# A change to a kernel

A Trainium2 kernel in raw Bass. Each change is traced through the code before it is run; then its result is given, and at the end why.

## The inputs

From the reference program:

~~~python
kernel_name = 'mk_metaformer_d4_conv_nchw256_r4_2789e0'
~~~

The reference program's inputs, by name, type and shape:

~~~text
x: float32 [4, 64, 16, 16]
L0_conv_W: float32 [64, 64]
L0_conv_b: float32 [64]
L0_ffn_Wr: float32 [64, 8]
L0_ffn_br: float32 [8]
L0_ffn_W1: float32 [8, 64, 128]
L0_ffn_b1: float32 [8, 128]
L0_ffn_W2: float32 [8, 128, 64]
L0_ffn_b2: float32 [8, 64]
L0_ffn_gamma: float32 [64]
L0_ffn_beta: float32 [64]
L1_conv_w1: float32 [64, 64, 1, 1]
L1_conv_b1: float32 [64]
L1_conv_w3: float32 [64, 64, 3, 3]
L1_conv_b3: float32 [64]
L1_conv_w5: float32 [64, 64, 5, 5]
L1_conv_b5: float32 [64]
L1_conv_wq: float32 [32, 64, 1, 1]
L1_conv_bq: float32 [32]
L1_conv_wk: float32 [32, 64, 1, 1]
L1_conv_bk: float32 [32]
L1_conv_wv: float32 [64, 64, 1, 1]
L1_conv_bv: float32 [64]
L1_conv_sigma: float32 []
L1_conv_ca_w1: float32 [4, 64, 1, 1]
L1_conv_ca_w2: float32 [64, 4, 1, 1]
L1_conv_sa_w: float32 [1, 2, 7, 7]
L1_conv_tail_w: float32 [64, 128, 1, 1]
L1_conv_tail_b: float32 [64]
L1_ffn_Wg: float32 [64, 8]
L1_ffn_bg: float32 [8]
L1_ffn_W1: float32 [8, 64, 256]
L1_ffn_b1: float32 [8, 256]
L1_ffn_W2: float32 [8, 256, 64]
L1_ffn_b2: float32 [8, 64]
L2_conv_conv_w: float32 [64, 256]
L2_conv_gamma: float32 [64]
L2_conv_beta: float32 [64]
L2_ffn_gate_w: float32 [64, 8]
L2_ffn_gate_b: float32 [8]
L2_ffn_W1: float32 [8, 64, 128]
L2_ffn_b1: float32 [8, 128]
L2_ffn_W2: float32 [8, 128, 64]
L2_ffn_b2: float32 [8, 64]
L3_conv_Wk: float32 [64, 64]
L3_conv_bk: float32 [64]
L3_conv_Wq: float32 [64, 64]
L3_conv_bq: float32 [64]
L3_conv_Wv: float32 [64, 64]
L3_conv_bv: float32 [64]
L3_conv_Wr: float32 [64, 64]
L3_conv_br: float32 [64]
L3_conv_w_dw: float32 [64, 2]
L3_ffn_gate_w: float32 [64, 8]
L3_ffn_gate_b: float32 [8]
L3_ffn_W1: float32 [8, 64, 128]
L3_ffn_b1: float32 [8, 128]
L3_ffn_W2: float32 [8, 128, 64]
L3_ffn_b2: float32 [8, 64]
~~~

## The kernel

This version passes the check below. Parts that the changes do not touch are left out, as marked.

~~~python
import math
import numpy as np
import concourse.bass as bass
from concourse import mybir
from contextlib import ExitStack
BATCH, CH, SIDE = 4, 64, 16
PIX = SIDE * SIDE
HALVES, INNER = 2, BATCH // 2
PART = HALVES * CH
COLS = INNER * PIX
TILES = COLS // 128
EXPERTS, TOP_K = 8, 2
HIDDEN = [128, 256, 128, 128]
PAD_SIDE = SIDE + 4
TAPS = 25
LEVELS = 3
LN_EPS = [1e-6, 1e-5, 1e-5, 1e-6, 1e-5, 1e-6, 1e-5, 1e-6, 1e-5]
def pack_plan():
    plan = {
        "first": [("center", 128), ("average", 128), ("eps6", 1), ("eps5", 1), ("minus_one", 1), ("one", 1)],
        "l0": [("identity", 128), ("W", 128), ("b_row", 64), ("router", 16), ("router_b", 8), ("e_b1", 8),
               ("e_b2", 8), ("gamma", 1), ("beta", 1), ("rank", 64)],
# ... lines 23 to 39 left out
def metaformer(nc, a):
    F32, F16, BF16 = mybir.dt.float32, mybir.dt.float16, mybir.dt.bfloat16
    ALU, ACT, AX = mybir.AluOpType, mybir.ActivationFunctionType, mybir.AxisListType.X
    mm, tr = nc.tensor.matmul, nc.tensor.transpose
    act = nc.scalar.activation
    V, G = nc.vector, nc.gpsimd
    SPANS, WIDTHS = pack_plan()
    with ExitStack() as ctx:
        def sb(name, shape, dt=F32):
            return ctx.enter_context(nc.sbuf_tensor(name, shape, dt))
        def sem(name):
            return ctx.enter_context(nc.semaphore(name))
        both = [ctx.enter_context(nc.psum_tensor(f"banks{2 * i}{2 * i + 1}", [128, 1024], F32)) for i in range(2)]
        bank = [both[i // 2][:, (i % 2) * 512:(i % 2 + 1) * 512] for i in range(4)]
        bank += [ctx.enter_context(nc.psum_tensor(f"bank{i}", [128, 512], F32)) for i in range(4, 8)]
# ... lines 55 to 84 left out
        def P(p, name):
            o, w = SPANS[p][name]
            return pack[p][:, o:o + w]
        def chunk(t, j):
            return t[:, j * PIX:(j + 1) * PIX]
        def tile(t, i):
            return t[:, i * 128:(i + 1) * 128]
# ... lines 92 to 104 left out
        S = {n: sem(n) for n in names}
        block = ctx.enter_context(nc.Block())
        @block.sync
        def _(sp):
            sp.dma_start(x_in[:, :], a["x"]).then_inc(S["x_loaded"], 16)
            sp.dma_start(pack["l0"][:, :], a["pack_l0"]).then_inc(S["l0_loaded"], 16)
            sp.dma_start(stage[0][:, :], a["w1_0"]).then_inc(S["w1_loaded0"], 16)
            sp.dma_start(w2[0][:, :], a["w2_0"]).then_inc(S["w2_loaded0"], 16)
            sp.dma_start(conv5[:, :], a["conv5"]).then_inc(S["conv_loaded"], 16)
            sp.dma_start(conv3[:, :], a["conv3"]).then_inc(S["conv_loaded"], 16)
            sp.dma_start(conv1[:, :], a["conv1"]).then_inc(S["conv_loaded"], 16)
            sp.dma_start(stage[1][:, :], a["w1_1"]).then_inc(S["w1_loaded1"], 16)
            sp.dma_start(w2[1][:, :], a["w2_1"]).then_inc(S["w2_loaded1"], 16)
            sp.dma_start(toeplitz[:, :], a["toeplitz"]).then_inc(S["toeplitz_loaded"], 16)
            sp.dma_start(pack["l2"][:, :], a["pack_l2"]).then_inc(S["l2_loaded"], 16)
            sp.dma_start(gauss[:, :], a["gauss"]).then_inc(S["gauss_loaded"], 16)
            for l in (2, 3):
                sp.dma_start(stage[l][:, :], a[f"w1_{l}"]).then_inc(S[f"w1_loaded{l}"], 16)
                sp.dma_start(w2[l][:, :], a[f"w2_{l}"]).then_inc(S[f"w2_loaded{l}"], 16)
            sp.dma_start(pack["l3"][:, :], a["pack_l3"]).then_inc(S["l3_loaded"], 16)
            for j in range(INNER):
                sp.wait_ge(S["x_ready"], 2 * 8 + j + 1 - 2)
                sp.dma_start(a["out"][:, j * PIX:(j + 1) * PIX], chunk(x[8], j)).then_inc(S["out_stored"], 16)
            sp.wait_ge(S["out_stored"], 32)
        mixer = [sb(f"mixer{i}", [128, COLS]) for i in range(6)]
        rs2, qnorm, lognorm, rnorm, unit, t_rows = mixer
        O, QK, gated, cbam, ao_n, nonlocal_ = mixer
# ... lines 132 to 150 left out
        R = [sb(f"R{h}", [96, COLS]) for h in range(2)]
        L = [sb(f"L{h}", [96, COLS]) for h in range(2)]
# ... lines 153 to 168 left out
        Z = sb("Z", [128, 8])
# ... lines 170 to 173 left out
        y_sb = spare
        tok = dict(zip("v l1 l2 ek e0 e1 e2 value".split(), spare))
        qs = sb("qs", [128, 24])
        ctx_bd = sb("ctx_bd", [128, 256])
# ... lines 178 to 183 left out
        SETUP = 10
        NE = EXPERTS
        def grid(ap):
            return ap.rearrange("p (y x) -> p y x", x=SIDE)
        pads = [padded[h][:, :].rearrange("p (b y x) -> p b y x", b=INNER, y=PAD_SIDE) for h in range(2)]
        def spread_to(ap, n):
            g = ap.shape[1]
            return ap.unsqueeze(2).broadcast_to([ap.shape[0], g, n])
        def repeat(ap, n):
            return ap.unsqueeze(1).broadcast_to([ap.shape[0], n, ap.shape[1]])
        def g8(ap):
            return ap.rearrange("p (g e) -> p g e", e=8)
        class Steps:
            def __init__(self, eng, name):
                self.eng, self.sem, self.n = eng, S[name], 0
            def mark(self, ins):
                ins.then_inc(self.sem, 1)
                self.n += 1
                return self.n
            def link(self, ins):
                self.mark(ins)
                self.eng.wait_ge(self.sem, self.n)
        def x_count(k, j):
            return 2 * (k - 1) + j + 1
        fc_of = [h // 128 for h in HIDDEN]
        unit_base = [sum(NE * fc_of[i] for i in range(l)) for l in range(4)]
        LN_FFN = [1, 4, 6, 8]
        TRANSPOSE_AT = 3
        L0_SHARE = 1
        SUM_ON_POOL = 5
        NORM_TAIL = [8, 7, 0, 7, 7, 7, 7, 7, 7]
        conv_ps, qk_ps, gate_ps = (bank[0], bank[2]), (bank[1], bank[6]), (bank[3], bank[2])
        @block.tensor
        def _(pe):
            def busy(n, out):
                cols = out.shape[-1]
                for _ in range(n):
                    mm(out, idle_work[:, 0:128], idle_work[:, 0:cols], start=True, stop=True)
            def norm(k, src, ready):
                for j in range(INNER):
                    ready(j)
                    mm(bank[4 + j][:, 0:PIX], P("first", "center"), chunk(src, j), start=True, stop=True)\
                        .then_inc(S["ln_centered"], 1)
                for j in range(INNER):
                    pe.wait_ge(S["ln_squared"], 2 * k + j + 1)
                    mm(bank[6 + j][:, 0:PIX], P("first", "average"), chunk(squares, j), start=True, stop=True)\
                        .then_inc(S["ln_variance"], 1)
                busy(NORM_TAIL[k], bank[0][:, :])
            def x_ready(k):
                return lambda j: pe.wait_ge(S["x_ready"], x_count(k, j))
            def experts(l, k):
                fc, base = fc_of[l], unit_base[l]
                if l:
                    pe.wait_ge(S["ln_out"], 2 * k + 2)
                    pe.wait_ge(S[f"l{l}_loaded"], 16)
                    for i in range(TILES):
                        last = mm(bank[7][:, i * 16:(i + 1) * 16], tile(normed[k], i), P(f"l{l}", "router"),
                                  start=True, stop=True)
                    last.then_inc(S["route_logits"], 1)
                busy(1, bank[0][:, :])
                pe.wait_ge(S[f"w1_split{l}"], 2)
                pe.wait_ge(S[f"w2_loaded{l}"], 16)
                units = NE * fc
                def wide_at(e):
                    return max(TRANSPOSE_AT + 1 + e // 2, fc * (e - 1) + 1)
                def wide(e):
                    if e == 0:
                        pe.wait_ge(S["route_rows"], l)
                    if e >= 2:
                        pe.wait_ge(S["moe_term"], (NE - 1) * (l - 1) + e - 1)
                    mm(bank[6 + e % 2][:, :], select[0:48, e * 128:(e + 1) * 128], rows[0:48, :],
                       start=True, stop=True).then_inc(S["moe_wide"], 1)
                def wides(u, after_down):
                    for e in range(NE if l else 0):
                        if wide_at(e) == u and (fc > 1 or e == NE - 1) == after_down:
                            wide(e)
                def down(v):
                    e, f = divmod(v, fc)
                    pe.wait_ge(S["moe_gelu"], base + v + 1)
                    if f == 0 and e >= 2:
                        pe.wait_ge(S["moe_y_sb"], (NE - 1) * l + e - 1)
                    for h in range(HALVES):
                        last = mm(bank[4 + e % 2][64 * h:64 * h + 64, :],
                                  w2[l][:, (f * NE + e) * CH:(f * NE + e + 1) * CH],
                                  hidden[v % 3][:, h * 512:(h + 1) * 512], start=f == 0, stop=f == fc - 1)
                    last.then_inc(S["moe_y"], 1)
                for u in range(units):
# ... lines 271 to 274 left out
                    for h in range(HALVES):
                        out = both[u % 2][:, h * 512:(h + 1) * 512]
                        if u == 0:
                            pe.wait_ge(S["split_lo"], 4 * l + 2 * h + 2)
                            pe.wait_ge(S["split_hi"], 4 * l + 2 * h + 2)
                        mm(out, w1_hi[l][:, at:at + 128], split_x[h][:, :], start=True, stop=False)
                        last = mm(out, w1_lo[l][:, at:at + 128], split_x[h][:, :], start=False, stop=True)
                    last.then_inc(S["moe_hidden"], 1)
                    wides(u, False)
                    if u:
                        down(u - 1)
                    wides(u, True)
                    if l and u == TRANSPOSE_AT:
                        pe.wait_ge(S["route_parts"], l)
# ... lines 289 to 292 left out
                down(units - 1)
                busy(6 if l == 1 else 11, bank[0][:, :])
            pe.wait_ge(S["idle_work_zero"], 1)
            busy(11, bank[0][:, :])
            pe.wait_ge(S["first_loaded"], 16)
            norm(0, x[0], lambda j: pe.wait_ge(S["x_loaded"], 16))
            pe.wait_ge(S["l0_loaded"], 16)
            pe.wait_ge(S["ln_out"], 2)
# ... lines 301 to 324 left out
            for j in range(INNER):
                last = mm(bank[7][:, 16 * j:16 * j + 16], usum_wide[:, j * 128:(j + 1) * 128], P("l0", "router"),
                          start=True, stop=True)
            last.then_inc(S["route_logits0"], 1)
            experts(0, 1)
            norm(2, total, lambda j: pe.wait_ge(S["l0_term"], 2 * (NE - L0_SHARE) + j + 1))
            norm(3, x[2], x_ready(2))
            busy(2, bank[0][:, :])
            image = lambda ap: ap.rearrange("p (y x) -> p y x", x=SIDE)
            def queries_keys(j):
                pe.wait_ge(S["l1_loaded"], 16)
                pe.wait_ge(S["conv_out"], j + 1)
                for h in range(HALVES):
                    last = mm(qk_ps[j][64 * h:64 * h + 64, 0:PIX], P("l1", f"qk{h}"), chunk(O, j), start=True, stop=True)
                last.then_inc(S["qk_done"], 1)
            def channel_hidden(j):
                pe.wait_ge(S["ca_in"], j + 1)
                pe.wait_ge(S["ca_top"], j + 1)
                mm(gate_ps[j][0:8, 0:2], P("l1", "ca1"), stats[:, 2 * j:2 * j + 2], start=True, stop=True)\
                    .then_inc(S["ca_h"], 1)
            def channel_gates(j):
                pe.wait_ge(S["small_loaded"], 64)
                pe.wait_ge(S["ca_r"], j + 1)
                mm(gate_ps[j][:, 0:1], ca2[0:8, :], ca_in[:, j:j + 1], start=True, stop=True).then_inc(S["ca_s"], 1)
            def values(j):
                pe.wait_ge(*((S["v_rows"], j) if j else (S["qk_sb"], 1)))
                for i in (2 * j, 2 * j + 1):
                    last = mm(tile(bank[1], i), tile(O, i), P("l1", "wv"), start=True, stop=True)
                last.then_inc(S["v_rows_ps"], 1)
            def distances(j):
                pe.wait_ge(S["qk_lin"], 4 * j + 4)
                pe.wait_ge(S["qk_sq"], 4 * j + 4)
                pe.wait_ge(S["pool_setup"], SETUP)
                for h in range(HALVES):
                    for m in range(2):
                        at = j * PIX + m * 128
                        last = mm(bank[4 + 2 * j + h][:, m * PIX:(m + 1) * PIX], L[h][0:96, at:at + 128],
                                  R[h][0:96, j * PIX:(j + 1) * PIX], start=True, stop=True)
                    last.then_inc(S["dist"], 1)
            def gated_tokens(j):
                pe.wait_ge(S["gated_c"], j + 1)
                for m in range(2):
                    last = tr(tile(gate_ps[j], m), tile(gated, 2 * j + m), P("l0", "identity"))
                last.then_inc(S["c_tok"], 1)
            def spatial_gates(j):
                pe.wait_ge(S["toeplitz_loaded"], 16)
                pe.wait_ge(S["sa_in"], 2 * j + 2)
                for c in range(2):
                    for n in range(2):
                        at = 8 * j + 4 * c + 2 * n
                        last = mm(gate_ps[j][0:2, 0:PIX], sa_feat[:, at:at + 2],
                                  toeplitz[:, (2 * c + n) * PIX:(2 * c + n + 1) * PIX],
                                  start=c + n == 0, stop=c + n == 2)
                last.then_inc(S["sa_ps"], 1)
            def spatial_map(j):
                pe.wait_ge(S["sa_map"], j + 1)
                mm(gate_ps[j][:, 0:PIX], to_half[:, :], sa[:, 4 * PIX * j + 3 * PIX:4 * PIX * (j + 1)],
                   start=True, stop=True).then_inc(S["sa_bc"], 1)
            def attend(j):
                pe.wait_ge(S["v_rows"], j + 1)
                pe.wait_ge(S["attn"], 2 * j + 2)
                for r in range(4):
                    for m in range(2):
                        for h in range(HALVES):
                            i = 2 * j + h
                            at = i * 512 + m * PIX + r
                            last = mm(bank[j][64 * h:64 * h + 64, r * 65:(r + 1) * 65],
                                      attn[:, at:at + 4 * 63 + 1:4],
                                      v_rows[:, (2 * (2 * j + m) + h) * 65:(2 * (2 * j + m) + h + 1) * 65],
                                      start=m == 0, stop=m == 1)
                last.then_inc(S["ao_ps"], 1)
            pe.wait_ge(S["conv_split"], 2)
            pe.wait_ge(S["borders_zero"], 2)
            for j in range(INNER):
                pe.wait_ge(S["v_hi"], 2 * j + 2)
                pe.wait_ge(S["v_lo"], 2 * j + 2)
                for t in range(TAPS):
                    if j == 1:
                        if t == 3:
                            queries_keys(0)
                        if t == 5:
                            channel_hidden(0)
                        if t == 7:
                            channel_gates(0)
                        if t == 9:
                            values(0)
                        if t == 13:
                            gated_tokens(0)
                            distances(0)
                        if t == 17:
                            spatial_gates(0)
                    dy, dx = divmod(t, 5)
                    for n, w in enumerate((conv_hi, conv_lo)):
                        for h in range(HALVES):
                            last = mm(image(conv_ps[j][64 * h:64 * h + 64, 0:PIX]), w[:, t * CH:(t + 1) * CH],
                                      pads[h][:, j, dy:dy + SIDE, dx:dx + SIDE],
                                      start=t == 0 and n == 0, stop=t == TAPS - 1 and n == 1)
                last.then_inc(S["conv_done"], 1)
            queries_keys(1)
            channel_hidden(1)
            attend(0)
            channel_gates(1)
            spatial_map(0)
            values(1)
            gated_tokens(1)
            distances(1)
            spatial_gates(1)
            attend(1)
            spatial_map(1)
            for j in range(INNER):
                pe.wait_ge(S["cbam_done"], j + 1)
                mm(gate_ps[j][:, 0:PIX], P("l1", "tail0"), chunk(cbam, j), start=True, stop=False)
                pe.wait_ge(S["nonlocal_in"], j + 1)
                mm(gate_ps[j][:, 0:PIX], P("l1", "tail1"), chunk(nonlocal_, j), start=False, stop=True)\
                    .then_inc(S["tail"], 1)
            norm(4, x[3], x_ready(3))
            experts(1, 4)
            norm(5, x[4], x_ready(4))
            pe.wait_ge(S["l2_loaded"], 16)
            pe.wait_ge(S["ln_out"], 12)
            mm(bank[0][:, :], P("l2", "w0"), normed[5][:, :], start=True, stop=True).then_inc(S["w0_ps"], 1)
            pe.wait_ge(S["haar"], 3)
            for i in range(3):
                last = mm(bank[1][:, 0:128], P("l2", f"w{i + 1}"), detail[:, i * 128:(i + 1) * 128],
                          start=i == 0, stop=i == 2)
            last.then_inc(S["z_ps"], 1)
            busy(18, bank[3][:, :])
            pe.wait_ge(S["bn_stats"], 1)
            mm(bank[2][:, 0:2], P("l2", "pair_mean"), bn[:, 6:8], start=True, stop=True).then_inc(S["bn_ps"], 1)
            busy(14, bank[3][:, :])
            norm(6, x[5], x_ready(5))
            experts(2, 6)
            norm(7, x[6], x_ready(6))
            U = normed[7]
            pe.wait_ge(S["l3_loaded"], 16)
            pe.wait_ge(S["gauss_loaded"], 16)
            pe.wait_ge(S["ln_out"], 16)
            for i in range(TILES):
                last = tr(tile(bank[3], i), tile(U, i), P("l0", "identity"))
            last.then_inc(S["vtok_ps"], 1)
            mm(bank[0][:, :], P("l3", "wk"), U[:, :], start=True, stop=True).then_inc(S["k_ps"], 1)
            pe.wait_ge(S["vtok"], 1)
            for j in range(INNER):
# ... lines 468 to 471 left out
            for i in range(TILES):
                last = mm(tile(bank[1], i), tile(U, i), P("l3", "wq"), start=True, stop=True)
            last.then_inc(S["q_ps"], 1)
            def to_tokens(b, src):
                for i in range(TILES):
                    last = tr(tile(bank[b], i), tile(src, i), P("l0", "identity"))
                last.then_inc(S["tok_ps"], 1)
            pe.wait_ge(S["e_key"], 2)
            to_tokens(0, ekey)
            for i in range(TILES):
                last = mm(tile(bank[2], i), tile(U, i), P("l3", "wv"), start=True, stop=True)
            last.then_inc(S["v3_ps"], 1)
            pe.wait_ge(S["e_lev"], 2)
# ... lines 485 to 501 left out
            for j in range(INNER):
                for v, (en, ln) in enumerate((("e0", "v"), ("e1", "l1"), ("e2", "l2"))):
                    for n in range(2):
                        for h in range(HALVES):
# ... lines 506 to 528 left out
        def _(sc):
            sc.dma_start(pack["first"][:, :], a["pack_first"]).then_inc(S["first_loaded"], 16)
            nc.scalar.preload_act_table_set("natural_log_exp_and_others")
            st = Steps(sc, "act_chain")
            def norm(k):
                eps = P("first", "eps6" if LN_EPS[k] == 1e-6 else "eps5")
                for j in range(INNER):
                    sc.wait_ge(S["ln_centered"], 2 * k + j + 1)
                    act(chunk(squares, j), bank[4 + j][:, 0:PIX], ACT.Square).then_inc(S["ln_squared"], 1)
                for j in range(INNER):
                    sc.wait_ge(S["ln_variance"], 2 * k + j + 1)
                    st.link(act(chunk(log_var, j), bank[6 + j][:, 0:PIX], ACT.Ln, bias=eps))
                    act(chunk(rstd, j), chunk(log_var, j), ACT.Exp, scale=-0.5).then_inc(S["ln_rstd"], 1)
            def split(k, l):
                for h in range(HALVES):
                    for j in range(INNER):
                        if h == 0:
                            sc.wait_ge(S["ln_out"], 2 * k + j + 1)
                        act(chunk(split_x[h], j)[64 * h:64 * h + 64, :], chunk(normed[k], j)[64 * h:64 * h + 64, :],
                            ACT.Copy).then_inc(S["split_hi"], 1)
                nc.scalar.preload_act_table_set("gelu_and_others")
            def tanh_half(out, in_):
                return act(out, in_, ACT.Tanh, scale=0.5)
            def experts(l, between):
                fc, base = fc_of[l], unit_base[l]
                between(-1)
                for u in range(NE * fc):
                    e, f = divmod(u, fc)
                    sc.wait_ge(S["moe_hidden"], base + u + 1)
                    if u >= 3:
                        sc.wait_ge(S["moe_y"], base + u - 2)
                    act(hidden[u % 3][:, :], both[u % 2][:, :], ACT.Gelu,
                        bias=P(f"l{l}", "e_b1")[:, e * fc + f:e * fc + f + 1]).then_inc(S["moe_gelu"], 1)
                    between(u)
                    if u and u % fc == 0:
                        e = u // fc - 1
                        sc.wait_ge(S["moe_y"], base + u)
                        act(y_sb[e], bank[4 + e % 2][:, :], ACT.Identity, bias=P(f"l{l}", "e_b2")[:, e:e + 1])\
                            .then_inc(S["moe_y_sb"], 1)
                if l:
                    sc.wait_ge(S["moe_wide"], NE * l)
                    act(last_wide[:, :], bank[7][:, :], ACT.Copy).then_inc(S["last_wide"], 1)
                nc.scalar.preload_act_table_set("natural_log_exp_and_others")
            def route_exp(l):
                def step(u):
                    if u < 0:
                        sc.wait_ge(S["route_shift"], l)
                        tanh_half(rt["exp"][:, :], rt["shifted"][:, :]).then_inc(S["route_exp"], 1)
                return step
# ... lines 578 to 590 left out
            def image_routing(u):
                if u in (-1, 2, 3):
                    n = (-1, 2, 3).index(u)
                    sc.wait_ge(S["l0_exp_in"], n + 1)
                    a_in, a_out = (("shifted", "prob"), ("shifted2", "prob2"), ("shifted3", "exp3"))[n]
                    tanh_half(l0[a_out][:, :], l0[a_in][:, :]).then_inc(S["l0_exp"], 1)
# ... lines 597 to 605 left out
            def similarities(j):
                sc.wait_ge(S["neg_scale"], 1)
                marks = []
                for i in (2 * j, 2 * j + 1):
                    sc.wait_ge(S["dist"], i + 1)
                    cut = slice(i * 512, (i + 1) * 512)
                    marks.append(st.mark(act(simil[:, cut], bank[4 + i][:, :], ACT.Exp, scale=neg_scale[:, 0:1])))
                for i in (2 * j, 2 * j + 1):
                    cut = slice(i * 512, (i + 1) * 512)
                    sc.wait_ge(st.sem, marks[i - 2 * j])
                    act(attn[:, cut], simil[:, cut], ACT.Exp, bias=P("first", "minus_one")).then_inc(S["attn"], 1)
            def gate_pixels(j):
                part = [sa[:, (4 * j + n) * PIX:(4 * j + n + 1) * PIX] for n in range(4)]
                sc.wait_ge(S["sa_cl"], j + 1)
                st.link(act(part[1], part[0], ACT.Exp, scale=-1.0))
                st.link(act(part[2], part[1], ACT.Ln, bias=P("first", "one")[0:2, :]))
                act(part[3], part[2], ACT.Exp, scale=-1.0).then_inc(S["sa_map"], 1)
            for j in range(INNER):
# ... lines 624 to 626 left out
                sc.wait_ge(S["qk_done"], j + 1)
                act(chunk(QK, j), qk_ps[j][:, 0:PIX], ACT.Identity, bias=P("l1", "qk_b")).then_inc(S["qk_sb"], 1)
                sc.wait_ge(S["qk_sb"], j + 1)
                for h in range(HALVES):
# ... lines 631 to 688 left out
        def _(ve):
            st = Steps(ve, "dve_chain")
            TT, TS, STT = V.tensor_tensor, V.tensor_scalar, V.scalar_tensor_tensor
            def rmax(out, in_):
                return V.tensor_reduce(out, in_, AX, ALU.max)
            def rsum(out, in_):
                return V.tensor_reduce(out, in_, AX, ALU.add)
            def norm(k):
                for j in range(INNER):
                    ve.wait_ge(S["ln_rstd"], 2 * k + j + 1)
                    TT(chunk(normed[k], j), bank[4 + j][:, 0:PIX], chunk(rstd, j), ALU.mult).then_inc(S["ln_out"], 1)
            def split(k, l):
                for h in range(HALVES):
                    for j in range(INNER):
                        ve.wait_ge(S["split_hi"], 4 * l + 2 * h + j + 1)
                        here, other = slice(64 * h, 64 * h + 64), slice(64 - 64 * h, 128 - 64 * h)
                        TT(chunk(split_x[h], j)[other, :], chunk(normed[k], j)[here, :], chunk(split_x[h], j)[here, :],
                           ALU.subtract).then_inc(S["split_lo"], 1)
            def first_of(values, peak, n, rank, out):
                c = lambda name: rt[name][:, 0:n]
                s = lambda name: rs_[name][:, 0:n // 8]
                st.link(TT(g8(c("eq")), g8(values), spread_to(peak, 8), ALU.is_equal))
                st.link(TT(c("r"), c("eq"), rank[:, 0:n], ALU.mult))
                st.link(rmax(s("at"), g8(c("r"))))
                st.link(TT(g8(out), g8(c("r")), spread_to(s("at"), 8), ALU.is_equal))
            def without_first(values, n):
                st.link(STT(rt["rest"][:, 0:n], rt["oh1"][:, 0:n], -3e38, values, ALU.mult, ALU.add))
                st.link(rmax(rs_["peak2"][:, 0:n // 8], g8(rt["rest"][:, 0:n])))
            def exp_of(t, n):
                st.link(TS(rt["less"][:, 0:n], t, -1.0, 1.0, ALU.mult, ALU.add))
                st.link(V.reciprocal(rt["inverse"][:, 0:n], rt["less"][:, 0:n]))
                st.link(STT(t, t, 1.0, rt["inverse"][:, 0:n], ALU.add, ALU.mult))
            def route(l):
                p = f"l{l}"
                ve.wait_ge(S["route_logits"], l)
                st.link(TT(g8(rt["logit"][:, :]), g8(bank[7][:, 0:64]), repeat(P(p, "router_b"), 8), ALU.add))
                st.link(rmax(rs_["peak"][:, :], g8(rt["logit"][:, :])))
                TT(g8(rt["shifted"][:, :]), g8(rt["logit"][:, :]), spread_to(rs_["peak"][:, :], 8), ALU.subtract)\
                    .then_inc(S["route_shift"], 1)
                ve.wait_ge(S["route_shift"], l)
                rank, oh1, oh2, rest = P("l0", "rank"), rt["oh1"][:, :], rt["oh2"][:, :], rt["rest"][:, :]
                first_of(rt["logit"][:, :], rs_["peak"][:, :], 64, rank, oh1)
                without_first(rt["logit"][:, :], 64)
                t, less, inverse = (rt[name][:, :] for name in ("exp", "less", "inverse"))
                ve.wait_ge(S["route_exp"], l)
                st.mark(TS(less, t, -1.0, 1.0, ALU.mult, ALU.add))
                st.link(TT(g8(rt["eq"][:, :]), g8(rest), spread_to(rs_["peak2"][:, :], 8), ALU.is_equal))
                st.mark(V.reciprocal(inverse, less))
                st.link(TT(rt["r"][:, :], rt["eq"][:, :], rank[:, :], ALU.mult))
                st.mark(STT(t, t, 1.0, inverse, ALU.add, ALU.mult))
                st.link(rmax(rs_["at"][:, :], g8(rt["r"][:, :])))
                if l > 1:
                    st.mark(rsum(rs_["sum"][:, :], g8(t)))
                st.link(TT(g8(oh2), g8(rt["r"][:, :]), spread_to(rs_["at"][:, :], 8), ALU.is_equal))
                if l > 1:
                    st.mark(V.reciprocal(rs_["inv"][:, :], rs_["sum"][:, :]))
                st.link(TT(rt["mask"][:, :], oh1, oh2, ALU.add))
                st.link(TT(rt["picked"][:, :], rt["mask"][:, :], rt["exp"][:, :], ALU.mult))
                if l == 1:
                    st.link(rsum(rs_["sum"][:, :], g8(rt["picked"][:, :])))
                    st.link(V.reciprocal(rs_["inv"][:, :], rs_["sum"][:, :]))
                st.link(TT(g8(rt["weight"][:, :]), g8(rt["picked"][:, :]), spread_to(rs_["inv"][:, :], 8), ALU.mult))
                part = [parts[:, :].rearrange("p (g a e) -> p g a e", a=3, e=8)[:, :, n, :] for n in range(3)]
                st.link(V.tensor_copy(part[0], g8(rt["weight"][:, :])))
                st.link(TT(g8(rt["rem"][:, :]), g8(rt["weight"][:, :]), part[0], ALU.subtract))
                st.link(V.tensor_copy(part[1], g8(rt["rem"][:, :])))
                TT(part[2], g8(rt["rem"][:, :]), part[1], ALU.subtract).then_inc(S["route_parts"], 1)
                ve.wait_ge(S["route_transposed"], l)
                V.tensor_copy(rows[:, :], bank[7][0:48, :].bitcast(BF16)[:, 0:COLS]).then_inc(S["route_rows"], 1)
            def experts(l):
                base, k, terms = unit_base[l] + NE * fc_of[l], NE * (l - 1), (NE - 1) * l
                for e in range(NE - 1):
                    ve.wait_ge(S["moe_wide"], k + e + 1)
                    ve.wait_ge(S["moe_y_sb"], (NE - 1) * l + e + 1)
                    if e >= 3 and e != SUM_ON_POOL:
                        ve.wait_ge(S["moe_total"], SUM_ON_POOL * (l - 1) + e - 2)
                    out = rest if e == SUM_ON_POOL else term[e % 3]
                    TT(out[:, :], y_sb[e], bank[6 + e % 2][:, :], ALU.mult).then_inc(S["moe_term"], 1)
                ve.wait_ge(S["moe_total"], SUM_ON_POOL * l)
                ve.wait_ge(S["moe_term"], terms - 1)
                st.link(TT(rest[:, :], rest[:, :], total[:, :], ALU.add))
                ve.wait_ge(S["moe_term"], terms)
                st.mark(TT(rest[:, :], rest[:, :], term[(NE - 2) % 3][:, :], ALU.add))
                ve.wait_ge(S["last_wide"], l)
                ve.wait_ge(S["moe_y"], base)
                for j in range(INNER):
                    st.mark(STT(chunk(term[1], j), chunk(bank[4 + (NE - 1) % 2], j), P(f"l{l}", "e_b2")[:, NE - 1:NE],
                                chunk(last_wide, j), ALU.add, ALU.mult))
                for j in range(INNER):
                    ve.wait_ge(st.sem, st.n - 1 + j)
                    TT(chunk(x[2 * l + 2], j), chunk(term[1], j), chunk(rest, j), ALU.add).then_inc(S["x_ready"], 1)
            V.memset(idle_work[:, :], 0.0).then_inc(S["idle_work_zero"], 1)
            ve.wait_ge(S["w1_loaded0"], 16)
# ... lines 782 to 801 left out
            for j in range(INNER):
                ve.wait_ge(S["l0_mixed"], j + 1)
                TT(chunk(x[1], j), bank[5 + j][:, 0:PIX], chunk(x[0], j), ALU.add).then_inc(S["x_ready"], 1)
            for j in range(INNER):
                ve.wait_ge(S["ln_rstd"], 2 * 1 + j + 1)
# ... lines 807 to 879 left out
            for j in range(INNER):
                ve.wait_ge(S["l0_term"], 2 * (NE - L0_SHARE) + j - 1)
                STT(chunk(total, j), chunk(total, j), l0_b2s[:, j:j + 1], chunk(term[0], j), ALU.add, ALU.add)\
                    .then_inc(S["l0_term"], 1)
            norm(2)
            ve.wait_ge(S["l0_x1b"], 1)
            for j in range(INNER):
                ve.wait_ge(S["ln_out"], 2 * 2 + j + 1)
                STT(chunk(x[2], j), chunk(normed[2], j), P("l0", "gamma"), chunk(x1_beta, j), ALU.mult, ALU.add)\
                    .then_inc(S["x_ready"], 1)
            norm(3)
            ve.wait_ge(S["borders_zero"], 2)
            for j in range(INNER):
# ... lines 893 to 897 left out
            ve.wait_ge(S["l1_loaded"], 16)
            st.link(TS(neg_scale[:, :], P("l1", "sigma"), P("l1", "sigma"), -2.0, ALU.mult, ALU.mult))
            V.reciprocal(neg_scale[:, :], neg_scale[:, :]).then_inc(S["neg_scale"], 1)
            def gate_channels(j):
                mean, top = stats[:, 2 * j:2 * j + 1], stats[:, 2 * j + 1:2 * j + 2]
                gate = [ca[:, 4 * j + n:4 * j + n + 1] for n in range(4)]
                ve.wait_ge(S["conv_out"], j + 1)
                rmax(top, chunk(O, j)).then_inc(S["ca_top"], 1)
                TS(mean, mean, 1.0 / PIX, None, ALU.mult).then_inc(S["ca_in"], 1)
                ve.wait_ge(S["ca_h"], j + 1)
                relu = ca_relu[:, 2 * j:2 * j + 2]
                st.link(TS(relu, gate_ps[j][0:8, 0:2], 0.0, None, ALU.max))
                TT(ca_in[:, j:j + 1], relu[:, 0:1], relu[:, 1:2], ALU.add).then_inc(S["ca_r"], 1)
                ve.wait_ge(S["qk_sb"], j + 1)
                for h in range(HALVES):
                    V.tensor_copy(chunk(R[h], j)[0:32, :], chunk(QK, j)[64 * h:64 * h + 32, :]).then_inc(S["qk_lin"], 1)
                    TS(chunk(L[h], j)[0:32, :], chunk(QK, j)[64 * h + 32:64 * h + 64, :], -2.0, None, ALU.mult)\
                        .then_inc(S["qk_lin"], 1)
                    if h == 0:
                        ve.wait_ge(S["ca_s"], j + 1)
                        TS(gate[0], gate_ps[j][:, 0:1], -80.0, None, ALU.max).then_inc(S["ca_cl"], 1)
                ve.wait_ge(S["ca_e"], j + 1)
                st.link(TS(gate[2], gate[1], 1.0, None, ALU.add))
                st.link(V.reciprocal(gate[3], gate[2]))
                TS(chunk(gated, j), chunk(O, j), gate[3], None, ALU.mult).then_inc(S["gated_c"], 1)
            def value_rows(j):
                ve.wait_ge(S["v_rows_ps"], j + 1)
                TT(v_rows[:, 4 * 65 * j:4 * 65 * (j + 1)].rearrange("p (g c) -> p g c", c=65)[:, :, 0:64],
                   chunk(bank[1], j).rearrange("p (g c) -> p g c", c=64), repeat(P("l1", "bv_row"), 4), ALU.add)\
                    .then_inc(S["v_rows"], 1)
            def token_features(j):
                ve.wait_ge(S["c_tok"], j + 1)
                by_group = gate_ps[j][:, 0:PIX].rearrange("p (g c) -> p g c", c=64)
                summed = st.mark(rsum(sa_feat[:, 8 * j:8 * j + 4], by_group))
                rmax(sa_feat[:, 8 * j + 4:8 * j + 8], by_group).then_inc(S["sa_in"], 1)
                ve.wait_ge(st.sem, summed)
                TS(sa_feat[:, 8 * j:8 * j + 4], sa_feat[:, 8 * j:8 * j + 4], 1.0 / CH, None, ALU.mult)\
                    .then_inc(S["sa_in"], 1)
            def gate_logits(j):
                ve.wait_ge(S["sa_ps"], j + 1)
                TS(sa[:, 4 * PIX * j:4 * PIX * j + PIX], gate_ps[j][0:2, 0:PIX], -80.0, None, ALU.max)\
                    .then_inc(S["sa_cl"], 1)
            def gate_both(j):
                ve.wait_ge(S["sa_bc"], j + 1)
                TT(chunk(cbam, j), gate_ps[j][:, 0:PIX], chunk(gated, j), ALU.mult).then_inc(S["cbam_done"], 1)
            def normalise(j):
                ve.wait_ge(S["ao_ps"], j + 1)
                got = bank[j][:, 0:4 * 65].rearrange("p (r c) -> p r c", c=65)
                iz = inv_z[:, 4 * j:4 * j + 4]
                st.link(V.reciprocal(iz.unsqueeze(2), got[:, :, 64:65]))
                st.link(TT(chunk(ao_n, j).rearrange("p (r c) -> p r c", c=64), got[:, :, 0:64], spread_to(iz, 64),
                           ALU.mult))
                TT(chunk(nonlocal_, j), chunk(ao_n, j), chunk(O, j), ALU.add).then_inc(S["nonlocal_in"], 1)
            gate_channels(0)
            value_rows(0)
            token_features(0)
            gate_logits(0)
            gate_channels(1)
            value_rows(1)
            token_features(1)
            gate_both(0)
            normalise(0)
            gate_logits(1)
            gate_both(1)
            normalise(1)
            for j in range(INNER):
                ve.wait_ge(S["tail"], j + 1)
                STT(chunk(x[3], j), gate_ps[j][:, 0:PIX], P("l1", "tail_b"), chunk(x[2], j), ALU.add, ALU.add)\
                    .then_inc(S["x_ready"], 1)
            norm(4)
            split(4, 1)
            route(1)
            experts(1)
            norm(5)
            ve.wait_ge(S["ln_out"], 12)
            duo = normed[5][:, :].rearrange("p (y t x) -> p y t x", t=2, x=SIDE)
            sm = row_sum[:, :].rearrange("p (y x t) -> p y x t", x=8, t=2)
            df = row_dif[:, :].rearrange("p (y x t) -> p y x t", x=8, t=2)
            det = [detail[:, n * 128:(n + 1) * 128].rearrange("p (y x) -> p y x", x=8) for n in range(3)]
            m1 = st.mark(TT(row_dif[:, :].rearrange("p (y x) -> p y x", x=16), duo[:, :, 0, :], duo[:, :, 1, :], ALU.subtract))
            m2 = st.mark(TT(row_sum[:, :].rearrange("p (y x) -> p y x", x=16), duo[:, :, 0, :], duo[:, :, 1, :], ALU.add))
            ve.wait_ge(st.sem, m1)
            TT(det[0], df[:, :, :, 0], df[:, :, :, 1], ALU.add).then_inc(S["haar"], 1)
            TT(det[2], df[:, :, :, 0], df[:, :, :, 1], ALU.subtract).then_inc(S["haar"], 1)
            ve.wait_ge(st.sem, m2)
            TT(det[1], sm[:, :, :, 0], sm[:, :, :, 1], ALU.subtract).then_inc(S["haar"], 1)
            ve.wait_ge(S["z_ps"], 1)
            zp = zpad[:, :].rearrange("p (y x) -> p y x", x=10)
            st.link(TS(zp[:, :, 1:9], bank[1][:, 0:128].rearrange("p (y x) -> p y x", x=8), 1.0 / 32, None, ALU.mult))
            st.mark(V.tensor_copy(zp[:, :, 0:1], zp[:, :, 1:2]))
            st.link(V.tensor_copy(zp[:, :, 9:10], zp[:, :, 8:9]))
            hp = hpad[:, :].rearrange("p (b y x) -> p b y x", b=2, y=10)
            for b in range(2):
                r = slice(8 * b, 8 * b + 8)
                st.mark(STT(hp[:, b, 1:9, 0::2], zp[:, r, 1:9], 3.0, zp[:, r, 0:8], ALU.mult, ALU.add))
                st.mark(STT(hp[:, b, 1:9, 1::2], zp[:, r, 1:9], 3.0, zp[:, r, 2:10], ALU.mult, ALU.add))
            ve.wait_ge(st.sem, st.n)
            st.mark(V.tensor_copy(hp[:, :, 0, :], hp[:, :, 1, :]))
            st.link(V.tensor_copy(hp[:, :, 9, :], hp[:, :, 8, :]))
            for b in range(2):
                up = chunk(upsampled, b).rearrange("p (y t x) -> p y t x", t=2, x=SIDE)
                st.mark(STT(up[:, :, 0, :], hp[:, b, 1:9, :], 3.0, hp[:, b, 0:8, :], ALU.mult, ALU.add))
                st.mark(STT(up[:, :, 1, :], hp[:, b, 1:9, :], 3.0, hp[:, b, 2:10, :], ALU.mult, ALU.add))
            ve.wait_ge(st.sem, st.n)
            ve.wait_ge(S["w0_ps"], 1)
# ... lines 1003 to 1008 left out
            st.link(TT(bn[:, 10:11], bn[:, 6:7], bn[:, 8:9], ALU.subtract))
            STT(bn[:, 11:12], bn[:, 10:11], bn[:, 10:11], bn[:, 9:10], ALU.mult, ALU.add).then_inc(S["bn_var"], 1)
            st.link(TS(bn[:, 15:16], bn[:, 8:9], -1.0, None, ALU.mult))
            ve.wait_ge(S["l2_loaded"], 16)
            ve.wait_ge(S["bn_rstd"], 1)
            TT(bn[:, 14:15], bn[:, 13:14], P("l2", "gamma"), ALU.mult).then_inc(S["bn_ab"], 1)
            ve.wait_ge(S["bn_ab"], 1)
            STT(bn[:, 16:17], bn[:, 15:16], bn[:, 14:15], P("l2", "beta"), ALU.mult, ALU.add).then_inc(S["bn_ab"], 1)
            for j in range(INNER):
                ve.wait_ge(S["bn_out"], j + 1)
                TT(chunk(x[5], j), chunk(bn_relu, j), chunk(x[4], j), ALU.add).then_inc(S["x_ready"], 1)
            norm(6)
            split(6, 2)
            route(2)
            experts(2)
            norm(7)
            pairs = lambda t: t.rearrange("p (b n) -> p b n", b=INNER)
            pk = lambda c: peak[:, c:c + 3 * (INNER - 1) + 1:3]
            ve.wait_ge(S["ln_out"], 16)
            st.link(rmax(pk(2), pairs(normed[7][:, :])))
            TS(fbias[:, 2:2 + 4:3], pk(2), -1.0, None, ALU.mult).then_inc(S["field_bias"], 1)
            ve.wait_ge(S["l3_loaded"], 16)
            ve.wait_ge(S["k_ps"], 1)
            st.link(rmax(peak[:, 0:2], pairs(bank[0][:, :])))
            st.link(TS(peak[:, 0:2], peak[:, 0:2], P("l3", "bk"), None, ALU.add))
            STT(fbias[:, 0:2], peak[:, 0:2], -1.0, P("l3", "bk").broadcast_to([128, 2]), ALU.mult, ALU.add)\
                .then_inc(S["field_bias"], 1)
            for j in range(INNER):
# ... lines 1037 to 1091 left out
            for j in range(INNER):
                ve.wait_ge(S["final_ps"], j + 1)
                STT(chunk(x[7], j), bank[1 + j][:, 0:PIX], bias_out[:, 0:1], chunk(x[6], j), ALU.add, ALU.add)\
                    .then_inc(S["x_ready"], 1)
            norm(8)
            split(8, 3)
# ... lines 1098 to 1100 left out
        def _(po):
            po.dma_start(pack["l1"][:, :], a["pack_l1"]).then_inc(S["l1_loaded"], 16)
            po.dma_start(select[:, :], a["select"]).then_inc(S["small_loaded"], 16)
            po.dma_start(ident16[:, :], a["identity16"]).then_inc(S["small_loaded"], 16)
# ... lines 1105 to 1116 left out
            po.wait_ge(S["l1_loaded"], 16)
            G.tensor_tensor(sig2[:, :], P("l1", "cb1"), P("l1", "cb3"), ALU.add).then_inc(S["pool_chain"], 1)
            po.wait_ge(S["pool_chain"], 1)
            setup.link(G.tensor_tensor(conv_b[:, :], sig2[:, :], P("l1", "cb5"), ALU.add))
# ... lines 1121 to 1132 left out
            po.wait_ge(S["l0_loaded"], 16)
            po.wait_ge(S["x_ready"], 2)
            G.tensor_scalar(x1_beta[:, :], x[1][:, :], P("l0", "beta"), None, ALU.add).then_inc(S["l0_x1b"], 1)
            def split_weights(l):
                po.wait_ge(S[f"w1_loaded{l}"], 16)
                G.tensor_copy(w1_hi[l][:, :], stage[l][:, :]).then_inc(S[f"w1_split{l}"], 1)
                po.wait_ge(S[f"w1_split{l}"], 1)
                G.tensor_tensor(w1_lo[l][:, :], stage[l][:, :], w1_hi[l][:, :], ALU.subtract)\
                    .then_inc(S[f"w1_split{l}"], 1)
# ... lines 1142 to 1158 left out
            def accumulate(l):
                before = SUM_ON_POOL * (l - 1)
                for e in range(SUM_ON_POOL):
                    if e:
                        po.wait_ge(S["moe_total"], before + e)
                    po.wait_ge(S["moe_term"], (NE - 1) * (l - 1) + e + 1)
                    G.tensor_tensor(total[:, :], (total if e else x[2 * l + 1])[:, :], term[e % 3][:, :], ALU.add)\
                        .then_inc(S["moe_total"], 1)
# ... lines 1167 to 1177 left out
def _stacked_rows(m):
    return np.concatenate([m, m], axis=0)
def _both_halves(m):
    r, c = m.shape
    out = np.zeros((2 * r, 2 * c), m.dtype)
    out[:r, :c] = m
    out[r:, c:] = m
    return out
def _column(v):
    return _stacked_rows(v.reshape(-1, 1))
def _row(v):
    return np.tile(v.reshape(1, -1), (128, 1))
# ... lines 1190 to 1208 left out
    both = np.concatenate([m.T for m in maps], axis=1).astype(np.float32)
    return both.reshape(2, 128, 2 * PIX).transpose(1, 0, 2).reshape(128, -1)
def kernel(**inputs):
# ... lines 1212 to 1218 left out
    halves = np.tile(np.eye(64, dtype=np.float32), (2, 2)) * np.float32(0.5)
# ... lines 1220 to 1222 left out
    vals["l0"] = {"identity": eye, "W": _both_halves(v["L0_conv_W"].T), "b_row": _row(v["L0_conv_b"]),
                  "router": _both_halves(v["L0_ffn_Wr"]), "router_b": _row(v["L0_ffn_br"]),
                  "gamma": _column(v["L0_ffn_gamma"]), "beta": _column(v["L0_ffn_beta"]),
                  "rank": _row(np.tile(np.arange(8, 0, -1), 8))}
    qk = np.concatenate([v["L1_conv_wq"][:, :, 0, 0], v["L1_conv_wk"][:, :, 0, 0]], axis=0).T
    none = np.zeros_like(qk)
    tail = v["L1_conv_tail_w"][:, :, 0, 0]
    vals["l1"] = {"cb1": _column(v["L1_conv_b1"]), "cb3": _column(v["L1_conv_b3"]),
                  "cb5": _column(v["L1_conv_b5"]), "sigma": np.tile(v["L1_conv_sigma"].reshape(1, 1), (128, 1)),
# ... lines 1232 to 1282 left out
    for name, arr in arrays.items():
        arr = np.ascontiguousarray(arr)
        sent[f"in_{name}"] = arr
        aps[name] = nc.dram_tensor(f"in_{name}", arr.shape, mybir.dt.from_np(arr.dtype), kind="ExternalInput").ap()
    aps["out"] = nc.dram_tensor("out_x", (128, 512), mybir.dt.float32, kind="ExternalOutput").ap()
# ... lines 1288 to 1291 left out
~~~

## The check

Each version is built for the chip and then run in the instruction-level simulator with its race detector on. The run must end, and the outputs must be finite and agree with the reference within bounds. A version can fail by a data race, a semaphore race, a deadlock, NaN or inf, wrong values, a read of memory that it has not written, or a refusal by the build. The simulator fills memory that was never written with NaN and refuses most reads of bytes that still belong to an earlier tile.

## Change 1, to the kernel above

~~~diff
--- before.py
+++ after.py
@@ -213,22 +213,27 @@
         SUM_ON_POOL = 5
         NORM_TAIL = [8, 7, 0, 7, 7, 7, 7, 7, 7]
         conv_ps, qk_ps, gate_ps = (bank[0], bank[2]), (bank[1], bank[6]), (bank[3], bank[2])
+        tail_ps = (bank[3], bank[7])
         @block.tensor
         def _(pe):
             def busy(n, out):
                 cols = out.shape[-1]
                 for _ in range(n):
                     mm(out, idle_work[:, 0:128], idle_work[:, 0:cols], start=True, stop=True)
-            def norm(k, src, ready):
-                for j in range(INNER):
-                    ready(j)
-                    mm(bank[4 + j][:, 0:PIX], P("first", "center"), chunk(src, j), start=True, stop=True)\
-                        .then_inc(S["ln_centered"], 1)
+            def center(k, j, src, ready):
+                ready(j)
+                mm(bank[4 + j][:, 0:PIX], P("first", "center"), chunk(src, j), start=True, stop=True)\
+                    .then_inc(S["ln_centered"], 1)
+            def average(k):
                 for j in range(INNER):
                     pe.wait_ge(S["ln_squared"], 2 * k + j + 1)
                     mm(bank[6 + j][:, 0:PIX], P("first", "average"), chunk(squares, j), start=True, stop=True)\
                         .then_inc(S["ln_variance"], 1)
                 busy(NORM_TAIL[k], bank[0][:, :])
+            def norm(k, src, ready):
+                for j in range(INNER):
+                    center(k, j, src, ready)
+                average(k)
             def x_ready(k):
                 return lambda j: pe.wait_ge(S["x_ready"], x_count(k, j))
             def experts(l, k):
@@ -393,6 +398,12 @@
                                       v_rows[:, (2 * (2 * j + m) + h) * 65:(2 * (2 * j + m) + h + 1) * 65],
                                       start=m == 0, stop=m == 1)
                 last.then_inc(S["ao_ps"], 1)
+            def tail(j):
+                pairs = [("tail0", "cbam_done", cbam), ("tail1", "nonlocal_in", nonlocal_)]
+                for n, (weight, ready, src) in enumerate(pairs if j == 0 else pairs[::-1]):
+                    pe.wait_ge(S[ready], j + 1)
+                    last = mm(tail_ps[j][:, 0:PIX], P("l1", weight), chunk(src, j), start=n == 0, stop=n == 1)
+                last.then_inc(S["tail"], 1)
             pe.wait_ge(S["conv_split"], 2)
             pe.wait_ge(S["borders_zero"], 2)
             for j in range(INNER):
@@ -422,22 +433,20 @@
                 last.then_inc(S["conv_done"], 1)
             queries_keys(1)
             channel_hidden(1)
+            spatial_map(0)
+            channel_gates(1)
             attend(0)
-            channel_gates(1)
-            spatial_map(0)
             values(1)
             gated_tokens(1)
             distances(1)
             spatial_gates(1)
+            tail(0)
             attend(1)
+            center(4, 0, x[3], x_ready(3))
             spatial_map(1)
-            for j in range(INNER):
-                pe.wait_ge(S["cbam_done"], j + 1)
-                mm(gate_ps[j][:, 0:PIX], P("l1", "tail0"), chunk(cbam, j), start=True, stop=False)
-                pe.wait_ge(S["nonlocal_in"], j + 1)
-                mm(gate_ps[j][:, 0:PIX], P("l1", "tail1"), chunk(nonlocal_, j), start=False, stop=True)\
-                    .then_inc(S["tail"], 1)
-            norm(4, x[3], x_ready(3))
+            tail(1)
+            center(4, 1, x[3], x_ready(3))
+            average(4)
             experts(1, 4)
             norm(5, x[4], x_ready(4))
             pe.wait_ge(S["l2_loaded"], 16)
@@ -948,6 +957,10 @@
                 st.link(TT(chunk(ao_n, j).rearrange("p (r c) -> p r c", c=64), got[:, :, 0:64], spread_to(iz, 64),
                            ALU.mult))
                 TT(chunk(nonlocal_, j), chunk(ao_n, j), chunk(O, j), ALU.add).then_inc(S["nonlocal_in"], 1)
+            def add_input(j):
+                ve.wait_ge(S["tail"], j + 1)
+                STT(chunk(x[3], j), tail_ps[j][:, 0:PIX], P("l1", "tail_b"), chunk(x[2], j), ALU.add, ALU.add)\
+                    .then_inc(S["x_ready"], 1)
             gate_channels(0)
             value_rows(0)
             token_features(0)
@@ -958,12 +971,10 @@
             gate_both(0)
             normalise(0)
             gate_logits(1)
+            add_input(0)
+            normalise(1)
             gate_both(1)
-            normalise(1)
-            for j in range(INNER):
-                ve.wait_ge(S["tail"], j + 1)
-                STT(chunk(x[3], j), gate_ps[j][:, 0:PIX], P("l1", "tail_b"), chunk(x[2], j), ALU.add, ALU.add)\
-                    .then_inc(S["x_ready"], 1)
+            add_input(1)
             norm(4)
             split(4, 1)
             route(1)
~~~

### Trace

1. The hunks, in order.
   - A constant `tail_ps = (bank[3], bank[7])` is added.
   - PE `norm` is split into `center(k, j, ...)` (bank 4+j, `ln_centered`) and `average(k)` (`ln_squared`, bank 6+j, `ln_variance`, `busy`), and is rebuilt from them.
   - PE gains `tail(j)`: two accumulating matmuls into `tail_ps[j][:, 0:256]`. The order is tail0, tail1 for j=0 and tail1, tail0 for j=1. It increments `tail` once.
   - The PE body moves `spatial_map(0)` ahead of `channel_gates(1)` and `attend(0)`. `tail(0)` goes before `attend(1)`, `center(4,0)` before `spatial_map(1)`, then `tail(1)`, `center(4,1)`, `average(4)`.
   - DVE gains `add_input(j)`, the old tail body reading `tail_ps[j]`.
   - The DVE order becomes `gate_logits(1)`, `add_input(0)`, `normalise(1)`, `gate_both(1)`, `add_input(1)`.

2. `norm` for the other k. `norm` calls `center` for j=0,1 and then `average(k)`. The instruction stream is unchanged, with the same `ready(j)` before each matmul.

3. `spatial_map(0)` moved up. It waits `sa_map` >= 1 and writes bank 3.
   - Earlier users of bank 3 include `gated_tokens(0)`, `spatial_gates(0)` and, last of them, the DVE read in `gate_logits(0)`. That read increments `sa_cl`, ACT's `gate_pixels(0)` waits for it, and its last Exp increments `sa_map`. The bank is therefore free.
   - The weights `to_half` are another operand. `channel_gates(0)` has already waited `small_loaded` 64 at t=7, and the writer of `to_half` is among left-out lines. The matmul still follows `distances(0)`, which waits `pool_setup`, and follows `channel_gates(0)`, so no earlier wait that it needs is lost.

4. Can that move deadlock? PE now blocks on `sa_map` 1 before issuing `channel_gates(1)`.
   - DVE runs `gate_logits(0)` before `gate_channels(1)`, so `sa_cl` 1 needs only `spatial_gates(0)`, issued at t=17.
   - On ACT, `gate_pixels(0)` must not sit behind something needing `ca_s` 2, namely the channel-gate Exp of j=1. Its call lies in lines 631 to 688, left out. The printed head, `for j in range(INNER):` with `qk_done`, `qk_sb`, shows a per-j body.
   - The old PE order had `attend(0)`, needing `attn` 2, before `channel_gates(1)`. So `similarities(0)` already precedes the j=1 gate Exp on ACT.
   - No printed line puts `gate_pixels(0)` after j=1's gate. This remains a residual doubt, not a finding.

5. `channel_gates(1)` and `attend(0)` swapped.
   - `channel_gates(1)` writes bank 2 column 0 after `ca_r` 2. The DVE relu that reads bank 2 is linked before the TT that raises `ca_r`.
   - `attend(0)` writes bank 0 after `v_rows` 1 and `attn` 2. Conv j=0 in bank 0 was consumed before `conv_out` 1, which `queries_keys(0)` waited for.
   - The two write different banks.

6. `tail(0)`, bank 3.
   - The first matmul waits `cbam_done` 1, raised by `gate_both(0)`, the last reader of bank 3. The second waits `nonlocal_in` 1 from `normalise(0)`, which waits `ao_ps` 1 from `attend(0)`, already issued.
   - start=True then False, with no other matmul in bank 3 between. By the Trainium skill's PSUM page, start clears the written-bits of the whole bank and the second adds; the group is intact.

7. `tail(1)`, bank 7. Does bank 7 still hold distances?
   - `distances(1)` with h=1 writes `bank[4 + 2*1 + 1]` = bank 7. ACT reads it in `similarities(1)`, i=3.
   - Both simil reads take marks, and each attn Exp waits its own mark before raising `attn`. `attend(1)` waits `attn` 4 on PE before `tail(1)`, so bank 7's reader has finished.
   - The reversed pair starts on `nonlocal_in` 2 and ends on `cbam_done` 2. n=0 carries start and n=1 carries stop, and each weight still goes with its own source (tail1 with nonlocal_, tail0 with cbam). The sum is the same.

8. When is bank 7 next overwritten? `average(4)` with j=1 writes bank 7. It waits `ln_squared` 10, which follows `ln_centered` 10, from `center(4,1)`, which waits `x_ready` 6. That is `add_input(1)`, the reader of bank 7. The router matmul comes later still. Closed.

9. `center(4,0)`, bank 4.
   - `x_ready(3)` with j=0 waits `x_count(3,0)` = 2*2+0+1 = 5. Counts 1,2 are x[1], 3,4 are x[2], and `add_input(0)` gives 5. j=1 waits 6, given by `add_input(1)`. All increments come from DVE in strict queue order.
   - Bank 4's prior user is `distances(0)`, read by `similarities(0)`. PE waited `attn` 2. Bank 5 for j=1 is the same, i=1.
   - `ln_centered` reaches 9 then 10. ACT's `norm(4)` waits 2*4+1 and 2*4+2, so its Square may run between them on bank 4 only. PE meanwhile writes banks 2, 7 and 5. No bank is shared.
   - `squares` chunk 0 was last read by `average(3)`, long finished: x[2]'s `norm(3)` output fed the convolution.

10. The DVE/PE cycle for the end, run by hand.
   - DVE `gate_both(0)` needs `sa_bc` 1 (PE done). `normalise(0)` needs `ao_ps` 1 (done). `gate_logits(1)` needs `sa_ps` 2, and `spatial_gates(1)` precedes `tail(0)` on PE.
   - `add_input(0)` needs `tail` 1: `tail(0)` needs only the first two DVE steps.
   - `normalise(1)` needs `ao_ps` 2: `attend(1)` precedes `center(4,0)`. It needs `attn` 4 and `v_rows` 2, neither of which needs `tail(0)`, `add_input(0)` or `center(4,0)`.
   - PE `center(4,0)` needs `add_input(0)`, met. `spatial_map(1)` needs `sa_map` 2, from `gate_logits(1)` through ACT. `gate_both(1)` needs `sa_bc` 2. `tail(1)` needs both j=1 results. `add_input(1)` needs `tail` 2. `center(4,1)` follows. No cycle appears.

11. DVE neighbours.
   - `normalise(1)` links reciprocal and scaling, so its own reads after writes are ordered.
   - `gate_both(1)` reads gated chunk 1, written long before. PE waited `gated_c` 2 before `sa_bc` 2, so the write is complete.
   - `normalise(1)` reads bank 1 while PE's next work is on banks 4, 2, then 7 after `nonlocal_in` 2. `gate_both(1)` reads bank 2 while PE waits for `cbam_done` 2.
   - `add_input(0)` reads bank 3 while PE's `attend(1)` writes bank 1. After it, `center(4,0)` is held by `x_ready` 5.
   - The STT takes one PSUM tensor, one SBUF tensor and a pointer scalar, which is legal.

12. `busy(7)` after `average(4)` writes bank 0. Its last reader, `normalise(0)`, was followed by `nonlocal_in` 1 in `tail(0)`. `experts(1, 4)` then writes bank 3 through `both[1]`. Its DVE reader `add_input(0)` finished before `x_ready` 5, which PE waited for.

13. Weighing. No fault follows from the printed lines. The riskiest new access is `tail(1)` in bank 7, closed by `pe.wait_ge(S["attn"], 2 * j + 2)` in `attend(1)` before it and by the `x_ready` 6 wait after it. The leftover doubt is the unseen ACT position of `gate_pixels(0)`, which could only give a deadlock. The forecast is a pass.

Verdict before the run: it passes the check (chance of passing: 83 in 100).

### Result

The version passed the check.

## Why change 1 passed

A near version failed with a data race:

~~~text
PsumBankConflict: PSUM bank conflict (core 0): PE WRITE(banks23) and the earlier DVE READ(banks23) both use PSUM bank 2, partitions 0-31, and nothing orders them: the earlier instruction is DVE instruction #140 and engine PE is only synchronized with DVE instructions through #139.
Prior Instruction I-1912 : DVE TensorTensor wait:S[sa_bc]>=2 out=[dt.float32@mixer3_set+256:[[512, 128], [1, 256]]] in=[dt.float32@banks23_set:[[1024, 128], [1, 256]], dt.float32@mixer2_set+256:[[512, 128], [1, 256]]] op=AluOpType.mult  update:S[cbam_done]++1
[cut]
~~~

From that version to this one:

~~~diff
--- before.py
+++ after.py
@@ -214,4 +214,5 @@
         NORM_TAIL = [8, 7, 0, 7, 7, 7, 7, 7, 7]
         conv_ps, qk_ps, gate_ps = (bank[0], bank[2]), (bank[1], bank[6]), (bank[3], bank[2])
+        tail_ps = (bank[3], bank[7])
         @block.tensor
         def _(pe):
@@ -402,5 +403,5 @@
                 for n, (weight, ready, src) in enumerate(pairs if j == 0 else pairs[::-1]):
                     pe.wait_ge(S[ready], j + 1)
-                    last = mm(gate_ps[j][:, 0:PIX], P("l1", weight), chunk(src, j), start=n == 0, stop=n == 1)
+                    last = mm(tail_ps[j][:, 0:PIX], P("l1", weight), chunk(src, j), start=n == 0, stop=n == 1)
                 last.then_inc(S["tail"], 1)
             pe.wait_ge(S["conv_split"], 2)
@@ -959,5 +960,5 @@
             def add_input(j):
                 ve.wait_ge(S["tail"], j + 1)
-                STT(chunk(x[3], j), gate_ps[j][:, 0:PIX], P("l1", "tail_b"), chunk(x[2], j), ALU.add, ALU.add)\
+                STT(chunk(x[3], j), tail_ps[j][:, 0:PIX], P("l1", "tail_b"), chunk(x[2], j), ALU.add, ALU.add)\
                     .then_inc(S["x_ready"], 1)
             gate_channels(0)
~~~

The riskiest place is `tail(1)`. Its reversed pairs make the first matmul, with `start=True`, wait only for `nonlocal_in` 2. DVE now runs `normalise(1)` before `gate_both(1)`, so that wait covers DVE only up to the last instruction of `normalise(1)`. `gate_both(1)` may still be reading `gate_ps[1]`, which is `bank[2]`.

`tail_ps = (bank[3], bank[7])` keeps this right. Bank 7's earlier contents come from `distances(1)`. ACT reads them before `attn` 4, and PE waits for that in `attend(1)`. The next writer, `average(4)`, follows `x_ready` 6, raised by the new reader `add_input(1)`.

The near version wrote and read `gate_ps[j]` instead. Its message names DVE #140, a read of bank 2 that waits `sa_bc` >= 2 and increments `cbam_done`: this is `gate_both(1)`. PE is synchronized only through #139. The PE instruction is cut; it is likely that first `tail(1)` matmul.

In the original kernel `cbam_done` was awaited before the first tail matmul into `gate_ps[j]`. The deciding rule comes from the message and from the Trainium skill's PSUM page: two engines touching one bank and quadrant must be ordered.

On a chip. No chip run of this version is shown, and a pass in the simulator leaves that open.

The trace in hindsight. Step 7 decided the case: it found the reversed waits, the old reader of bank 7 in `similarities(1)`, and `attn` 4 on PE, and step 8 closed the next write with `x_ready` 6. Step 11 noted `gate_both(1)` reading bank 2, but the trace never said that keeping `gate_ps[1]` would have raced there. Steps 3 and 4 left the writer of `to_half` and ACT's call of `gate_pixels(0)` open, and step 5's claim that bank 0 was consumed before `conv_out` 1 rests on left-out lines. The pass settles in the simulator that no deadlock or reported race arises from them.

To carry over. When a reordered accumulation starts on a different semaphore, check that this semaphore still covers the last reader of the PSUM bank its first matmul writes; if not, check the old reader and next writer of any replacement bank.
